# Sum of squares for the hidden layer norm: a PE transpose and a ScalarE accumulation replace the mean-weight matmul

A Trainium2 kernel in raw Bass, reviewed for correctness before it was run.

## The reference

~~~python
import numpy as np
import jax
import jax.numpy as jnp
def _softmax(x, axis=-1):
    return jax.nn.softmax(x, axis=axis)
def _gelu(x):
    return jax.nn.gelu(x, approximate=True)
def _silu(x):
    return jax.nn.silu(x)
def _sigmoid(x):
    return jax.nn.sigmoid(x)
def _layernorm(x, axis=-1, eps=1e-05):
    m = jnp.mean(x, axis=axis, keepdims=True)
    v = jnp.var(x, axis=axis, keepdims=True)
    return (x - m) / jnp.sqrt(v + eps)
def _scatter_add(tgt, idx, src, axis=0):
    return tgt.at[idx].add(src)
def _segment_sum(src, seg, n):
    return jax.ops.segment_sum(src, seg, n)
kernel_name = 'mk_adj_preln_d4_adj_r2_38aceb'
def setup_inputs(seed: int=0):
    np.random.seed(seed)
    _w = jnp.asarray
    def _rec_inputs():
        import jax
        import jax.numpy as jnp
        _gk = jax.random.key(seed)
        x = 7.22e-05 + 1 * jax.random.normal(jax.random.fold_in(_gk, 1), (128, 128, 256), jnp.float32)
        _w = (1.0 + jnp.arange(128, dtype=jnp.float32)) ** (-0.5)
        _w = _w / _w.mean()
        _pij = jnp.clip(0.03125 * _w[:, None] * _w[None, :], 0.0, 1.0)
        _a = jax.random.uniform(jax.random.fold_in(_gk, 2), (128, 128, 128)) < _pij
        _a = jnp.logical_or(_a, jnp.swapaxes(_a, -1, -2))
        _a = jnp.logical_or(_a, jnp.eye(128, dtype=bool))
        _af = _a.astype(jnp.float32)
        _af = _af * jax.random.uniform(jax.random.fold_in(_gk, 3), (128, 128, 128), jnp.float32, 0.05, 1)
        adj = _af
        return (x, adj)
    x, adj = _rec_inputs()
    def _L0_gnn_setup():
        import jax, jax.numpy as jnp
        import numpy as np
        EPS_LN = 1e-05
        def hypergraph_conv(x, adj, W, b):
            N, C, _ = adj.shape
            H = (adj != 0).astype(x.dtype)
            w = adj.reshape(N, -1)[:, :C]
            xw = jnp.einsum('ncd,hd->nch', x, W)
            Dn = jnp.einsum('nce,ne->nc', H, w)
            Dn = jnp.where(Dn > 0, 1.0 / Dn, 0.0)
            Be = H.sum(axis=1)
            Be = jnp.where(Be > 0, 1.0 / Be, 0.0)
            m = Be[:, :, None] * jnp.einsum('nce,nch->neh', H, xw)
            out = Dn[:, :, None] * jnp.einsum('nce,neh->nch', H, m)
            return out + b
        def layer_norm(x, g, b):
            mu = jnp.mean(x, axis=-1, keepdims=True)
            var = jnp.var(x, axis=-1, keepdims=True)
            return (x - mu) * jax.lax.rsqrt(var + EPS_LN) * g + b
        key = jax.random.key(seed)
        ks = jax.random.split(key, 4)
        N, C, Din, Dh, Dout = (16, 512, 256, 512, 256)
        x = jax.random.normal(ks[0], (N, C, Din), dtype=jnp.float32)
        adj = jax.random.uniform(ks[1], (N, C, C), dtype=jnp.float32, minval=0.1, maxval=1.0)
        W1 = jax.random.normal(ks[2], (Dh, Din), dtype=jnp.float32) * (1.0 / np.sqrt(Din))
        b1 = jnp.zeros((Dh,), dtype=jnp.float32)
        gamma = jnp.ones((Dh,), dtype=jnp.float32)
        beta = jnp.zeros((Dh,), dtype=jnp.float32)
        W2 = jax.random.normal(ks[3], (Dout, Dh), dtype=jnp.float32) * (1.0 / np.sqrt(Dh))
        b2 = jnp.zeros((Dout,), dtype=jnp.float32)
        return {'x': x, 'adj': adj, 'W1': W1, 'b1': b1, 'gamma': gamma, 'beta': beta, 'W2': W2, 'b2': b2}
    _L0_gnn_all = _L0_gnn_setup()
    _L0_gnn_in = {k: v for k, v in _L0_gnn_all.items() if k in ('W1', 'b1', 'gamma', 'beta', 'W2', 'b2')}
    del _L0_gnn_all
    def _L1_gnn_setup():
        import jax, jax.numpy as jnp
        import numpy as np
        IN_F = 256
        OUT_F = 256
        ALPHA = 0.2
        NEG_INF = -9000000000000000.0
        key = jax.random.key(seed)
        k1, k2, k3, k4 = jax.random.split(key, 4)
        B, S = (8, 1024)
        hidden_state = jax.random.normal(k1, (B, S, IN_F), dtype=jnp.float32)
        adjacent_matrix = jax.random.uniform(k2, (B, S, S), dtype=jnp.float32)
        bound = 1.0 / np.sqrt(IN_F)
        W = jax.random.uniform(k3, (IN_F, OUT_F), dtype=jnp.float32, minval=-bound, maxval=bound)
        a_bound = 1.414 * np.sqrt(6.0 / (2 * OUT_F + 1))
        a = jax.random.uniform(k4, (2 * OUT_F, 1), dtype=jnp.float32, minval=-a_bound, maxval=a_bound)
        return {'hidden_state': hidden_state, 'adjacent_matrix': adjacent_matrix, 'W': W, 'a': a}
    _L1_gnn_all = _L1_gnn_setup()
    _L1_gnn_in = {k: v for k, v in _L1_gnn_all.items() if k in ('W', 'a')}
    del _L1_gnn_all
    def _L2_gnn_setup():
        import jax, jax.numpy as jnp
        import numpy as np
        B, N, DIN, DOUT, K = (4, 1024, 256, 256, 3)
        key = jax.random.key(seed)
        ks = jax.random.split(key, 8)
        X = jax.random.normal(ks[0], (B, N, DIN), dtype=jnp.float32)
        A = jax.random.uniform(ks[1], (B, N, N), dtype=jnp.float32)
        Wv = jax.random.normal(ks[2], (DIN, DOUT), dtype=jnp.float32) * 0.02
        bv = jax.random.normal(ks[3], (DOUT,), dtype=jnp.float32) * 0.02
        aw = jax.random.normal(ks[4], (2 * DOUT, 1), dtype=jnp.float32) * 0.05
        ab = jax.random.normal(ks[5], (1,), dtype=jnp.float32) * 0.05
        Wk = jax.random.normal(ks[6], (K, DIN, DOUT), dtype=jnp.float32) * 0.02
        bk = jax.random.normal(ks[7], (K, DOUT), dtype=jnp.float32) * 0.02
        return {'X': X, 'A': A, 'Wv': Wv, 'bv': bv, 'aw': aw, 'ab': ab, 'Wk': Wk, 'bk': bk}
    _L2_gnn_all = _L2_gnn_setup()
    _L2_gnn_in = {k: v for k, v in _L2_gnn_all.items() if k in ('Wv', 'bv', 'aw', 'ab', 'Wk', 'bk')}
    del _L2_gnn_all
    def _L3_gnn_setup():
        import jax, jax.numpy as jnp
        import numpy as np
        IN_DIM = 256
        ATT_DIM = 64
        B, N = (4, 2048)
        key = jax.random.key(seed)
        k1, k2, k3, k4 = jax.random.split(key, 4)
        x = jax.random.normal(k1, (B, N, IN_DIM), dtype=jnp.float32)
        adj_matrix = (jax.random.uniform(k2, (B, N, N)) < 0.05).astype(jnp.float32)
        W_qk = jax.random.normal(k3, (2 * ATT_DIM, IN_DIM), dtype=jnp.float32) / np.sqrt(IN_DIM)
        W_v = jax.random.normal(k4, (IN_DIM, IN_DIM), dtype=jnp.float32) / np.sqrt(IN_DIM)
        return {'x': x, 'adj_matrix': adj_matrix, 'W_qk': W_qk, 'W_v': W_v}
    _L3_gnn_all = _L3_gnn_setup()
    _L3_gnn_in = {k: v for k, v in _L3_gnn_all.items() if k in ('W_qk', 'W_v')}
    del _L3_gnn_all
    return {'x': x, 'adj': adj, 'L0_gnn_W1': _L0_gnn_in['W1'], 'L0_gnn_b1': _L0_gnn_in['b1'], 'L0_gnn_gamma': _L0_gnn_in['gamma'], 'L0_gnn_beta': _L0_gnn_in['beta'], 'L0_gnn_W2': _L0_gnn_in['W2'], 'L0_gnn_b2': _L0_gnn_in['b2'], 'L1_gnn_W': _L1_gnn_in['W'], 'L1_gnn_a': _L1_gnn_in['a'], 'L2_gnn_Wv': _L2_gnn_in['Wv'], 'L2_gnn_bv': _L2_gnn_in['bv'], 'L2_gnn_aw': _L2_gnn_in['aw'], 'L2_gnn_ab': _L2_gnn_in['ab'], 'L2_gnn_Wk': _L2_gnn_in['Wk'], 'L2_gnn_bk': _L2_gnn_in['bk'], 'L3_gnn_W_qk': _L3_gnn_in['W_qk'], 'L3_gnn_W_v': _L3_gnn_in['W_v']}
def reference(x, adj, L0_gnn_W1, L0_gnn_b1, L0_gnn_gamma, L0_gnn_beta, L0_gnn_W2, L0_gnn_b2, L1_gnn_W, L1_gnn_a, L2_gnn_Wv, L2_gnn_bv, L2_gnn_aw, L2_gnn_ab, L2_gnn_Wk, L2_gnn_bk, L3_gnn_W_qk, L3_gnn_W_v):
    import jax
    import jax.numpy as jnp
    def _L0_gnn_ref(x, adj, W1, b1, gamma, beta, W2, b2):
        import jax, jax.numpy as jnp
        import numpy as np
        EPS_LN = 1e-05
        def hypergraph_conv(x, adj, W, b):
            N, C, _ = adj.shape
            H = (adj != 0).astype(x.dtype)
            w = adj.reshape(N, -1)[:, :C]
            xw = jnp.einsum('ncd,hd->nch', x, W)
            Dn = jnp.einsum('nce,ne->nc', H, w)
            Dn = jnp.where(Dn > 0, 1.0 / Dn, 0.0)
            Be = H.sum(axis=1)
            Be = jnp.where(Be > 0, 1.0 / Be, 0.0)
            m = Be[:, :, None] * jnp.einsum('nce,nch->neh', H, xw)
            out = Dn[:, :, None] * jnp.einsum('nce,neh->nch', H, m)
            return out + b
        def layer_norm(x, g, b):
            mu = jnp.mean(x, axis=-1, keepdims=True)
            var = jnp.var(x, axis=-1, keepdims=True)
            return (x - mu) * jax.lax.rsqrt(var + EPS_LN) * g + b
        h = jax.nn.relu(hypergraph_conv(x, adj, W1, b1))
        h = layer_norm(h, gamma, beta)
        y = hypergraph_conv(h, adj, W2, b2)
        return y + x
    def _L1_gnn_ref(hidden_state, adjacent_matrix, W, a):
        import jax, jax.numpy as jnp
        import numpy as np
        IN_F = 256
        OUT_F = 256
        ALPHA = 0.2
        NEG_INF = -9000000000000000.0
        Wh = jnp.einsum('bsi,io->bso', hidden_state, W)
        Wh1 = Wh @ a[:OUT_F, :]
        Wh2 = Wh @ a[OUT_F:, :]
        e = Wh1 + jnp.swapaxes(Wh2, 1, 2)
        e = jax.nn.leaky_relu(e, negative_slope=ALPHA)
        attention = jnp.where(adjacent_matrix > 0.5, e, NEG_INF)
        attention = jax.nn.softmax(attention, axis=1)
        h_prime = jnp.einsum('bst,bto->bso', attention, Wh)
        return jax.nn.elu(h_prime)
    def _L2_gnn_ref(X, A, Wv, bv, aw, ab, Wk, bk):
        import jax, jax.numpy as jnp
        import numpy as np
        B, N, DIN, DOUT, K = (4, 1024, 256, 256, 3)
        d = Wv.shape[1]
        Xw = X @ Wv + bv
        sj = Xw @ aw[:d, 0]
        si = Xw @ aw[d:, 0]
        e = jax.nn.leaky_relu(sj[:, None, :] + si[:, :, None] + ab[0], negative_slope=0.2)
        alpha_matrix = A * jnp.exp(e)
        transition = alpha_matrix / (jnp.sum(alpha_matrix, axis=-1, keepdims=True) + 1e-12)
        H = jnp.zeros(X.shape[:-1] + (d,), dtype=X.dtype)
        Xk = X
        for k in range(Wk.shape[0]):
            H = H + Xk @ Wk[k] + bk[k]
            Xk = jnp.einsum('bij,bjd->bid', transition, Xk)
        return jax.nn.relu(H)
    def _L3_gnn_ref(x, adj_matrix, W_qk, W_v):
        import jax, jax.numpy as jnp
        import numpy as np
        IN_DIM = 256
        ATT_DIM = 64
        B, N = (4, 2048)
        qk = jnp.einsum('bnd,ed->bne', x, W_qk)
        q, k = jnp.split(qk, 2, axis=-1)
        v = jnp.einsum('bnd,ed->bne', x, W_v)
        inv_scale = 1.0 / ATT_DIM ** 0.5
        scores = jnp.einsum('bnd,bmd->bnm', q, k) * inv_scale
        w = jnp.sum(scores * adj_matrix, axis=-1, keepdims=True)
        w = jax.nn.softmax(w, axis=1)
        return w * v
    h = jnp.maximum(_layernorm(x, axis=-1), 0.0)
    x = x + _L0_gnn_ref(h, adj, L0_gnn_W1, L0_gnn_b1, L0_gnn_gamma, L0_gnn_beta, L0_gnn_W2, L0_gnn_b2)
    h = jnp.maximum(_layernorm(x, axis=-1), 0.0)
    x = x + _L1_gnn_ref(h, adj, L1_gnn_W, L1_gnn_a)
    h = jnp.maximum(_layernorm(x, axis=-1), 0.0)
    x = x + _L2_gnn_ref(h, adj, L2_gnn_Wv, L2_gnn_bv, L2_gnn_aw, L2_gnn_ab, L2_gnn_Wk, L2_gnn_bk)
    h = jnp.maximum(_layernorm(x, axis=-1), 0.0)
    x = x + _L3_gnn_ref(h, adj, L3_gnn_W_qk, L3_gnn_W_v)
    return x
_drawn_inputs = setup_inputs
def setup_inputs(seed=0):
    import zlib
    import numpy as np
    out = dict(_drawn_inputs(seed))
    spreads = {'L0_gnn_b1': (0.0, 0.1),
     'L0_gnn_gamma': (1.0, 0.2),
     'L0_gnn_beta': (0.0, 0.1),
     'L0_gnn_b2': (0.0, 0.8)}
    factors = {'L1_gnn_a': 8.0,
     'L2_gnn_Wv': 8.0,
     'L2_gnn_bv': 8.0,
     'L2_gnn_aw': 8.0,
     'L2_gnn_Wk': 2.982,
     'L2_gnn_bk': 8.0,
     'L3_gnn_W_qk': 8.0,
     'L3_gnn_W_v': 8.0}
    for name, (base, spread) in spreads.items():
        noise = np.random.default_rng([zlib.crc32(name.encode()), seed]).standard_normal(out[name].shape)
        drawn = base * np.exp(spread * noise) if base else spread * noise
        out[name] = jnp.asarray(drawn.astype(out[name].dtype))
    for name, factor in factors.items():
        out[name] = (out[name] * factor).astype(out[name].dtype)
    return out
~~~

## The kernel before

This version passed the check below.

Parts that the change does not touch are left out, as marked.

~~~python
from contextlib import ExitStack
import concourse.bass as bass
from concourse import mybir
F32 = mybir.dt.float32
F32R = mybir.dt.float32r
ALU = mybir.AluOpType
ACT = mybir.ActivationFunctionType
AX_X = mybir.AxisListType.X
EPS_LN = 1e-5
EPS_SUM = 1e-12
SLOPE = 0.2
NEG_INF = -9.0e15
TINY = 1.2e-38
EMPTY = 1e-30
P = 128
class Round:
    def __init__(self, i, groups, G, steady=False):
        self.i, self.G, self.total, self.steady = i, G, groups * G, steady
        def has(n):
            return steady or 0 <= n < groups
        self.has = lambda d: has(i + d)
        self.has_next, self.has_front, self.has_mid = has(i + 1), has(i), has(i - 1)
# ... lines 23 to 35 left out
        return self._value(self.i, k)
    def mid(self, k):
        return self._value(self.i - 1, k)
    def late(self, k):
        return self._value(self.i - 2, k)
    def tail(self, k):
        return self._value(self.i - 3, k)
    def loads(self, n):
        return (n + 1) * 16
def wait(eng, sem, value):
    if value is not None:
        eng.wait_ge(sem, value)
def gnn_stack(nc, x, adjT, w1T, w2T, cols, rows, l1_w, l2_wv, l2_wk, wvT, wqkT, out):
    N, C, D = x.shape
    DH = w1T.shape[1]
    KC = D // P
    HC = DH // P
    G = 4
    GROUPS = N // G
    PAIRS = G // 2
    FIRST_STEADY = 4
    ATT = wqkT.shape[1] // 2
    assert C == P and G * C == 512 and GROUPS > FIRST_STEADY + 1
    K2, K1, K0, KALL = 0, D + 2, 2 * D + 2, 3 * D + 2
    R = {}
    at = 0
    for name, n in (("b2", D), ("a1", D), ("a2", D), ("aw1", D), ("aw2", D), ("bv", D), ("bk0", D), ("bk1", D),
                    ("bk2", D), ("ab", 1)):
        R[name] = (at, n)
        at += n
    ROWS = at
    with ExitStack() as ctx:
        def sb(name, *shape):
            return ctx.enter_context(nc.sbuf_tensor(name, [P, *shape], F32))
        def split(name, *shape):
            return [ctx.enter_context(nc.sbuf_tensor(f"{name}_{part}", [P, *shape], F32R)) for part in ("hi", "lo")]
        def sem(name):
            return ctx.enter_context(nc.semaphore(name))
        ps = ctx.enter_context(nc.psum_tensor("ps", [P, 8, 512], F32))
        ident = sb("ident", P)
        ones = sb("ones", P)
        mean_w = sb("mean_w", P)
        c0 = sb("c0", 6)
# ... lines 79 to 92 left out
        adj_l = sb("adj_l", G, C)
        inc_T = sb("inc_T", G, C)
        cnt = sb("cnt", 2, G)
        binc_T = sb("binc_T", G, C + 1)
        pen = sb("pen", G, C)
        stats = sb("stats", 4, G, 6)
        mv = sb("mv", 4, G, 2)
        var_e = sb("var_e", 5, G)
        rs = sb("rs", 5, G)
        h0 = sb("h0", G, D)
        xb = sb("xb", G, D)
        res0 = sb("res0", G, D)
        deg = sb("deg", 3, G)
        s_sb = sb("s_sb", G, C)
        gt = sb("gt", G, C)
        nmr = sb("nmr", 2, G)
        yTs = split("yT", KC, G * C)
        hT = sb("hT", HC, G * C)
        hTs = split("hT", HC, G * C)
        sq = sb("sq", HC, G * C)
        hst = sb("hst", G)
        hmean = sb("hmean", 2, G)
        z = sb("z", G, D)
        x1 = sb("x1", G, D)
        h = sb("h", G, D)
        h1Ts = split("h1T", G, KC, C)
        wh12 = sb("wh12", G, 2)
        q = sb("q", G, C)
        qmax = sb("qmax", G)
        pT = sb("pT", G, C)
        unread = sb("unread", 6, G)
        zsum = sb("zsum", G)
        rz = sb("rz", G)
        wh = sb("wh", G, D)
        el = sb("el", G, D)
        x2 = sb("x2", G, D)
        h2Ts = split("h2T", G, KC, C)
        p2 = sb("p2", G, D + 1)
        sij = sb("sij", G, 2)
        sjc = sb("sjc", 2, G)
        zb = sb("zb", G, C)
        alT = sb("alT", G, C)
        p10 = sb("p10", G, 2 * D)
# ... lines 136 to 153 left out
            return flat[:, at:at + n].rearrange(f"p ({dims}) -> p {dims}", **dict(zip(dims.split()[:-1], sizes)))
        raw_w1 = stage(x2, 0, "c n", KC, DH)
        raw_w2 = stage(x4, 0, "c n", HC, D)
        w2c = stage(x3, 0, "c n", HC, D)
        raw_l1 = stage(p10, 0, "c n", KC, D)
        raw_wv = stage(alT, 0, "c n", KC, D)
        raw_wk = stage(vqk, 0, "k c n", 3, KC, D)
        raw_l3 = stage(x3n, 0, "c n", KC, D + 2 * ATT)
        raw_rows = stage(p10, 4 * D, "n", 4 * D)[0:1]
        raw_bv = stage(el, 0, "n", D)[0:1]
        raw_bk = stage(el, D, "n", D)[0:3]
        bv_rep = stage(zb, 0, "n", D)
        scrap = stage(zb, D, "n", D)
        names = """
        x_loaded adj_f_loaded adj_m_loaded adj_l_loaded stored
        rows_loaded cols_loaded w1_loaded w2_loaded b2_loaded l1_loaded wv_loaded wk_loaded l3_loaded
        consts_made pool_zero rows_used table_loaded w1_ready w2_scaled w2_bias w2_mean w2_centred w2_hi w2_ready
        weights_hi weights_lo q_scaled a_spread aw_spread dotted cols_hi cols_ready
        counted inv_b binc_ready pen_ready x_read
        st0 ag0 h0_ready var0 rs0_ready xb_ready
        s_ready s_copied deg_a deg_b deg_ready rd_spread gt_ready nm0 nmr_ready filled res0_ready
        yT_ready yT_copied yT_lo u_ready hT_ready hT_hi hT_lo sq_step sq_half sq_done hsums_ready zr_ready hst_ready hm_a hvar_ready vare_h rsh_ready z_ready
        c2_ready x1_ready st1 ag1 h1_ready var1 rs1_ready
        h1T_ready h1T_copied h1T_lo wh_ready wh_kept wh12_ready b1_spread q_ready lz lr_ready pT_ready rz_ready pT_scaled
        att_ready el_ready ea_ready x2_ready
        st2 ag2 h2_ready var2 rs2_ready h2T_ready h2T_copied h2T_lo p2_ready p2_copied sij_ready sjc_a sjc_ready b2_spread zb_ready zb5_ready eb_ready al_ready
        p10_ready p10_copied ap_ready rsum_a rsum_ready z1_ready p0b_ready az_ready vb_ready relu_ready x3_ready x3_moved
        st3 ag3 h3_ready var3 rs3_ready h3T_ready h3T_copied h3T_lo vqk_ready vqk_copied ak_ready qak_ready w_ready
        wT_ready wmax_ready wex_ready wz_ready wn_ready wback_ready wcol_ready vw_ready x4_ready
        """.split()
        S = {n: sem(n) for n in names}
        BANK = {"u": (0, 4, 3, 2), "y": (0, 7), "s": (4, 5), "d": (0,), "c2": (6, 5), "h1": (7, 1), "wh": (2, 3, 4,
                5), "b1": (6,), "att": (1, 5), "h2": (4, 3), "p2": (4, 5, 6, 7), "p10": (7, 6, 7, 6), "b2": (5,),
                "z": (1, 2, 3, 4), "ap": (0, 1, 2, 3), "az": (0, 3), "h3": (0, 5), "vqk": (4, 1, 6, 7), "ak": (6,),
                "row": (1,), "turn": (7,)}
        def bank(name, k=0):
            return ps[:, BANK[name][k], :]
        def bank_pair(name, g):
            return ps[:, BANK[name][g // 2], (g % 2) * D:(g % 2 + 1) * D]
        def four(name):
            b = BANK[name]
            return ps[:, b[0]:b[3] + 1:b[1] - b[0]]
        def rounds(eng, body, first=None):
# ... lines 197 to 255 left out
        def _(pe):
            def product(dst, lhsT, rhs, chunks):
                for c in range(chunks):
                    last = pe.matmul(dst, lhsT(c), rhs(c), start=(c == 0), stop=(c == chunks - 1))
# ... lines 260 to 273 left out
            def row_sum(dst, col, rhs):
                product(dst, lambda c: col(c).broadcast_to((P, P)), rhs, HC).then_inc(S["w2_bias"], 1)
            def first_weights(r):
                pe.wait_ge(S["cols_loaded"], 16)
                pe.wait_ge(S["w2_loaded"], 16)
                pe.wait_ge(S["hT_hi"], r.front(1))
                row_sum(ps[:, 0, 0:D], lambda c: cols_sb[:, 2, c:c + 1], lambda c: raw_w2[:, c, :])
            def first_mean(r):
# ... lines 282 to 290 left out
            def second_rows(r):
                pe.wait_ge(S["yT_lo"], r.front(G))
                pe.wait_ge(S["w2_centred"], HC)
                spread_rows(ps[:, 6, :], raw_rows[:, 2 * D:4 * D]).then_inc(S["aw_spread"], 1)
                spread_rows(ps[:, 7, 0:D], raw_bk).then_inc(S["aw_spread"], 1)
                spread_rows(ps[:, 7, D:2 * D], raw_bv).then_inc(S["aw_spread"], 1)
            def next_s(r, b):
                if b == 0:
                    wait(pe, S["vqk_copied"], r.late(1))
                    if not r.has_late:
                        wait(pe, S["z_ready"], r.front(G))
                elif b == 1:
                    wait(pe, S["x1_ready"], r.front(G))
                for g in (2 * b, 2 * b + 1):
                    pe.wait_ge(S["binc_ready"], r.next(g + 1))
                    product(bank("s", b)[:, (g % 2) * (C + 1):(g % 2 + 1) * (C + 1)],
                            lambda c: inc_T[:, g, :], lambda c: binc_T[:, g, :], 1).then_inc(S["s_ready"], 1)
            def spread(dst, col):
                return pe.transpose(dst, col.broadcast_to((P, P)), ident[:])
# ... lines 310 to 317 left out
            def next_y(r, c):
# ... lines 319 to 325 left out
                for g in range(G):
                    pe.wait_ge(S["h0_ready"], r.next(g + 1))
                    last = product(bank("y", c)[:, g * C:(g + 1) * C], lambda k: h0[:, g, c * P:(c + 1) * P],
                                   lambda k: gt[:, g, :], 1)
                last.then_inc(S["yT_ready"], 2)
            def front_w1(r, hc):
                if not r.steady and r.i == 0:
                    pe.wait_ge(S["w1_ready"], 1)
                pe.wait_ge(S["yT_copied"], r.front(G))
                if hc == 0:
                    wait(pe, S["yT_lo"], r.front(2))
                elif hc == 1:
                    wait(pe, S["wh_kept"], r.mid(3))
# ... lines 339 to 346 left out
                split_product(bank("u", hc), lambda a, c: w1s[a][:, c, hc * P:(hc + 1) * P],
                              lambda b, c: yTs[b][:, c, :], KC,
                              1, (S["yT_lo"], r.front(G))).then_inc(S["u_ready"], 1)
            def late_h3(r, b):
                if b == 0:
                    wait(pe, S["hT_hi"], r.front(1))
                    if not r.has_front:
                        wait(pe, S["vb_ready"], r.late(2))
# ... lines 355 to 359 left out
            def mid_h2(r, b):
                if b == 0:
                    wait(pe, S["hT_hi"], r.front(2))
                    if not r.has_front:
                        wait(pe, S["wh_kept"], r.mid(3))
                elif b == 1:
                    wait(pe, S["hT_hi"], r.front(3))
                    if not r.has_front:
                        wait(pe, S["vb_ready"], r.late(G))
                transposes(S["h2_ready"], r.mid, "h2", S["h2T_ready"], b)
            def front_h1(r, b):
                if b == 0:
                    wait(pe, S["wcol_ready"], r.tail(G))
                    if not r.has_tail:
                        wait(pe, S["p10_copied"], r.mid(3))
                        if not r.has_mid:
                            wait(pe, S["yT_lo"], r.front(G))
                elif b == 1:
                    wait(pe, S["vqk_copied"], r.late(2))
                    if not r.has_late:
                        wait(pe, S["z1_ready"], r.mid(2))
                        if not r.has_mid:
                            wait(pe, S["z_ready"], r.front(1))
                transposes(S["h1_ready"], r.front, "h1", S["h1T_ready"], b)
            def transposes(h_ready, value, name, ready, b):
# ... lines 385 to 408 left out
            def mid_p10(r, g):
# ... lines 410 to 412 left out
                if g == 0:
                    wait(pe, S["yT_lo"], r.front(G))
                    if not r.has_front:
                        wait(pe, S["vqk_copied"], r.tail(G))
# ... lines 417 to 437 left out
            def front_w2(r, g):
                if not r.steady and r.i == 0:
                    pe.wait_ge(S["w2_ready"], 3)
                if g == 0:
                    wait(pe, S["wex_ready"], r.tail(G))
                    if not r.has_tail:
                        wait(pe, S["x2_ready"], r.mid(2))
                elif g == 1:
                    wait(pe, S["hT_ready"], r.front(G))
                elif g == 2:
                    wait(pe, S["h2T_lo"], r.mid(G))
                    if not r.has_mid:
                        wait(pe, S["hT_hi"], r.front(3))
                elif g == 3:
                    wait(pe, S["p2_copied"], r.mid(1))
                    if not r.has_mid:
                        wait(pe, S["hT_hi"], r.front(2))
                pe.wait_ge(S["hT_hi"], r.front(G))
                high_passes(*z_product(g))
            def front_w2_low(r, g):
                pe.wait_ge(S["hT_lo"], r.front(G))
                low_pass(*z_product(g)).then_inc(S["zr_ready"], 1)
            def front_sums(r, g):
                pe.wait_ge(S["sq_done"], r.front(G))
                product(bank("z", g)[:, D + 2:D + 3], lambda c: sq[:, 0, g * C:(g + 1) * C],
                        lambda c: mean_w[:, 0:1], 1).then_inc(S["hsums_ready"], 1)
            def mid_ap(r, g):
                pe.wait_ge(S["al_ready"], r.mid(G))
                pe.wait_ge(S["p2_copied"], r.mid(g + 1))
                if g == 0:
                    wait(pe, S["h3T_lo"], r.late(2))
                    if not r.has_late:
                        wait(pe, S["hT_hi"], r.front(1))
                elif g == 1:
                    wait(pe, S["z_ready"], r.front(1))
                    if not r.has_front:
                        wait(pe, S["wex_ready"], r.tail(G))
                elif g == 2:
                    wait(pe, S["z_ready"], r.front(2))
                    if not r.has_front:
                        wait(pe, S["wh_kept"], r.mid(1))
                elif g == 3:
                    wait(pe, S["z_ready"], r.front(3))
                    if not r.has_front:
                        wait(pe, S["h2T_lo"], r.mid(G))
                product(bank("ap", g)[:, 0:D + 1], lambda c: alT[:, g, :], lambda c: p2[:, g, :],
                        1).then_inc(S["ap_ready"], 1)
            def late_vqk(r, g):
                if not r.steady and r.i == 2:
                    pe.wait_ge(S["weights_lo"], 5)
                if g == 0:
                    wait(pe, S["z_ready"], r.front(G))
                    if not r.has_front:
                        wait(pe, S["p2_copied"], r.mid(1))
# ... lines 492 to 509 left out
            def front_c2(r, g):
                if g == 0:
                    wait(pe, S["p10_copied"], r.mid(2))
                elif g == 2:
                    wait(pe, S["h3T_lo"], r.late(G))
                    if not r.has_late:
                        wait(pe, S["zb_ready"], r.mid(G))
                        if not r.has_mid:
                            wait(pe, S["deg_ready"], r.front(G))
                pe.wait_ge(S["z_ready"], r.front(g + 1))
                product(bank_pair("c2", g), lambda c: gt[:, g, :],
                        lambda c: z[:, g, :], 1).then_inc(S["c2_ready"], 1)
            def mid_az(r, g):
                pe.wait_ge(S["z1_ready"], r.mid(g + 1))
# ... lines 524 to 529 left out
                product(bank_pair("az", g), lambda c: alT[:, g, :],
                        lambda c: p1[:, g, :], 1).then_inc(S["az_ready"], 1)
            def front_wh(r, g):
                if not r.steady and r.i == 0:
                    pe.wait_ge(S["weights_lo"], 1)
                    pe.wait_ge(S["cols_ready"], 5)
                if g == 0:
                    wait(pe, S["z1_ready"], r.mid(3))
                    if not r.has_mid:
                        wait(pe, S["z_ready"], r.front(2))
                elif g == 1:
                    wait(pe, S["z1_ready"], r.mid(G))
                    if not r.has_mid:
                        wait(pe, S["z_ready"], r.front(3))
                elif g == 2:
                    wait(pe, S["deg_ready"], r.next(G))
# ... lines 546 to 565 left out
            def front_att(r, g):
# ... lines 567 to 572 left out
                product(bank_pair("att", g), lambda c: pT[:, g, :],
                        lambda c: wh[:, g, :], 1).then_inc(S["att_ready"], 1)
            def late_ak(r):
                pe.wait_ge(S["vqk_copied"], r.late(G))
# ... lines 577 to 584 left out
            def tail_row(r):
                pe.wait_ge(S["w_ready"], r.tail(G))
                wait(pe, S["x2_ready"], r.mid(2))
                if not r.has_mid:
                    wait(pe, S["vqk_copied"], r.tail(2))
                pe.transpose(bank("row")[0:G, 0:C], wrow[:], ident[:]).then_inc(S["wT_ready"], G)
            def tail_turn(r):
                pe.wait_ge(S["wn_ready"], r.tail(G))
                wait(pe, S["p10_copied"], r.mid(3))
                if not r.has_mid:
                    wait(pe, S["vqk_copied"], r.tail(G))
                pe.transpose(bank("turn")[:, 0:G], wex[0:G, :], ident[0:G, 0:G]).then_inc(S["wback_ready"], G)
            def body(r):
                if r.has_front:
# ... lines 599 to 707 left out
            rounds(pe, body, first)
        @block.scalar
        def _(act):
            def scaled(dst, src, scale):
                return act.activation(dst, src, ACT.Copy, scale=scale)
            def copy_vqk(r, g):
                if g == 0:
                    wait(act, S["vw_ready"], r.tail(2 if r.has_mid else G))
                act.wait_ge(S["rs3_ready"], r.late(G))
                act.wait_ge(S["vqk_ready"], r.late(g + 1))
                scaled(vqk[:, g, :], bank("vqk", g)[:, 0:D + 2 * ATT], rs[:, 3, g:g + 1]).then_inc(S["vqk_copied"], 1)
            def square(r, k):
                act.wait_ge(S["hT_ready"], r.front(2 * k + 2))
                act.activation(sq[:, 2 * k:2 * k + 2, :], hT[:, 2 * k:2 * k + 2, :],
                               ACT.Square).then_inc(S["sq_step"], G // 2)
            def copy_u(r, hc):
                act.wait_ge(S["u_ready"], r.front(hc + 1))
                kinds = [(hT, "hT_ready"), (hTs[0], "hT_hi")]
                for dst, ready in kinds[::-1] if hc == HC - 1 else kinds:
                    act.activation(dst[:, hc, :], bank("u", hc), ACT.Relu,
                                   bias=cols_sb[:, 0, hc:hc + 1]).then_inc(S[ready], 1)
            def tail_exp(r):
                act.wait_ge(S["wmax_ready"], r.tail(G))
                act.activation(wex[0:G, :], bank("row")[0:G, 0:C], ACT.Exp, bias=wsm[0:G, 0:1],
                               accum_out=wsm[0:G, 1:2]).then_inc(S["wex_ready"], G)
            def copy_h2T(r, b):
                act.wait_ge(S["h2T_ready"], r.mid(2 * b + 2))
                act.activation(h2Ts[0][:, 2 * b:2 * b + 2], bank("h2", b), ACT.Relu).then_inc(S["h2T_copied"], 2)
            def copy_h1T(r, b):
                act.wait_ge(S["h1T_ready"], r.front(2 * b + 2))
                act.activation(h1Ts[0][:, 2 * b:2 * b + 2], bank("h1", b), ACT.Relu).then_inc(S["h1T_copied"], 2)
            def weigh(r, b):
                act.wait_ge(S["wcol_ready"], r.tail(G))
                if r.steady or r.i > 3:
                    act.wait_ge(S["stored"], r.loads(r.i - 4))
                for g in (2 * b, 2 * b + 1):
                    scaled(x4[:, g, :], vqk[:, g, 0:D], wcol[:, g:g + 1]).then_inc(S["vw_ready"], 1)
            def copy_p2(r, g):
                act.wait_ge(S["sij_ready"], r.mid(G))
                scaled(p2[:, g, 0:D], bank("p2", g)[:, 0:D], rs[:, 2, g:g + 1]).then_inc(S["p2_copied"], 1)
            def exp_edges(r, b):
                act.wait_ge(S["sjc_ready"], r.mid(G))
                act.wait_ge(S["b2_spread"], r.mid(G))
                for g in (2 * b, 2 * b + 1):
                    act.activation(zb[:, g, :], bank("b2")[:, g * C:(g + 1) * C], ACT.Exp, bias=sjc[:, 1, g:g + 1],
                                   scale=SLOPE).then_inc(S["zb5_ready"], 1)
                for g in (2 * b, 2 * b + 1):
                    act.activation(bank("b2")[:, g * C:(g + 1) * C], bank("b2")[:, g * C:(g + 1) * C], ACT.Exp,
                                   bias=sjc[:, 0, g:g + 1]).then_inc(S["eb_ready"], 1)
            def keep_x3(r):
                wait(act, S["x4_ready"], r.tail(G))
                act.wait_ge(S["x3_ready"], r.late(G))
                act.activation(x3[:], x3n[:], ACT.Copy).then_inc(S["x3_moved"], G)
            def norm_x(r, b):
                act.wait_ge(S["nmr_ready"], r.next(G))
                wait(act, S["res0_ready"], r.front(G))
                for g in (2 * b, 2 * b + 1):
                    act.activation(h0[:, g, :], x_in[:, g, :], ACT.Relu, bias=nmr[:, 1, g:g + 1],
                                   scale=rs[:, 0, g:g + 1]).then_inc(S["h0_ready"], 1)
            def copy_s(r, b):
                act.wait_ge(S["s_ready"], r.next(2 * b + 2))
                act.activation(s_sb[:, 2 * b:2 * b + 2, :],
                               bank("s", b)[:, 0:2 * (C + 1)].rearrange("p (g c) -> p g c", g=2)[:, :, 0:C],
                               ACT.Copy).then_inc(S["s_copied"], 2)
            def relu_p0(r):
                act.wait_ge(S["vb_ready"], r.mid(G))
# ... lines 774 to 778 left out
            def softmax(r, b):
                act.wait_ge(S["lr_ready"], r.front(2 * b + 2))
                for g in (2 * b, 2 * b + 1):
                    act.activation(pT[:, g, :], pT[:, g, :], ACT.Exp, bias=qmax[:, g:g + 1],
                                   accum_out=zsum[:, g:g + 1]).then_inc(S["pT_ready"], 1)
            def elu_exp(r, b):
                act.wait_ge(S["ea_ready"], r.front(2 * b + 2))
# ... lines 786 to 789 left out
            def copy_yT(r, c):
                act.wait_ge(S["yT_ready"], r.next(2 * c + 2))
                act.activation(yTs[0][:, c, :], bank("y", c), ACT.Copy).then_inc(S["yT_copied"], 2)
            def copy_p10(r, g):
                wait(act, S["x3_ready"], r.late(G))
# ... lines 795 to 797 left out
            def body(r):
# ... lines 799 to 802 left out
                if r.has_mid:
                    copy_h2T(r, 0)
                if r.has_front:
                    copy_u(r, 3)
                if r.has_mid:
                    copy_h2T(r, 1)
                    copy_p10(r, 0)
                if r.has_tail:
                    tail_exp(r)
                if r.has_front:
                    square(r, 0)
                    square(r, 1)
                if not r.steady and r.i == 0:
                    wide_hi()
                if r.has_mid:
                    copy_p2(r, 0)
                    copy_p2(r, 1)
                    copy_p2(r, 2)
                    copy_p2(r, 3)
                    exp_edges(r, 0)
                    exp_edges(r, 1)
                if r.has_late:
                    copy_h3T(r, 0)
                if r.has_mid:
                    copy_p10(r, 1)
                    copy_p10(r, 2)
                if r.has_late:
                    copy_h3T(r, 1)
                if r.has_tail:
                    weigh(r, 0)
                    weigh(r, 1)
                if r.has_late:
                    copy_vqk(r, 0)
                if r.has_mid:
                    copy_p10(r, 3)
                if r.has_next:
                    copy_s(r, 0)
                if r.has_late:
                    copy_vqk(r, 1)
                if r.has_front:
                    copy_h1T(r, 0)
                if r.has_next:
                    copy_s(r, 1)
# ... lines 846 to 875 left out
            def w1_hi():
                act.wait_ge(S["w1_loaded"], 16)
                act.activation(w1s[0][:], raw_w1, ACT.Copy).then_inc(S["weights_hi"], 1)
            def l1_hi():
                act.wait_ge(S["l1_loaded"], 16)
                act.activation(wl1s[0][:, :, 0:D], raw_l1, ACT.Copy).then_inc(S["weights_hi"], 1)
            def wide_hi():
                act.wait_ge(S["wk_loaded"], 48)
                for k, at in enumerate((K2, K1, K0)):
                    act.activation(wl2s[0][:, :, at:at + D], raw_wk[:, k], ACT.Copy).then_inc(S["weights_hi"], 1)
                act.wait_ge(S["l3_loaded"], 32)
                act.activation(wl3s[0][:, :, 0:D], raw_l3[:, :, 0:D], ACT.Copy).then_inc(S["weights_hi"], 1)
                scaled(raw_l3[:, :, D:D + ATT], raw_l3[:, :, D:D + ATT], float(ATT) ** -0.5).then_inc(S["q_scaled"], 1)
                act.wait_ge(S["q_scaled"], 1)
                act.activation(wl3s[0][:, :, D:], raw_l3[:, :, D:], ACT.Copy).then_inc(S["weights_hi"], 1)
            act.wait_ge(S["consts_made"], 1)
            act.activation(c0[:, 5:6], ones[:, 0:1], ACT.Exp).then_inc(S["table_loaded"], 1)
# ... lines 893 to 903 left out
        def _(pool):
# ... lines 905 to 909 left out
            def front_lo(r, hc):
                pool.wait_ge(S["hT_hi"], r.front(hc + 1))
                pool.wait_ge(S["hT_ready"], r.front(hc + 1))
                pool.tensor_tensor(hTs[1][:, hc, :], hT[:, hc, :], hTs[0][:, hc, :],
                                   ALU.subtract).then_inc(S["hT_lo"], 1)
            def add_squares(r, k):
                pool.wait_ge(S["sq_step"], r.front(2 * k + 2))
                pool.tensor_tensor(sq[:, 2 * k, :], sq[:, 2 * k, :], sq[:, 2 * k + 1, :],
                                   ALU.add).then_inc(S["sq_half"], G // 2)
            def join_squares(r):
                pool.wait_ge(S["sq_half"], r.front(G))
                pool.tensor_tensor(sq[:, 0, :], sq[:, 0, :], sq[:, 2, :], ALU.add).then_inc(S["sq_done"], G)
            def add_x4(r, b):
                s = slice(2 * b, 2 * b + 2)
# ... lines 924 to 956 left out
            def constants():
                pool.memset(ones[:], 1.0).then_inc(S["consts_made"], 1)
                pool.memset(ident[:], 0.0).then_inc(S["pool_zero"], 1)
                pool.wait_ge(S["pool_zero"], 1)
                pool.affine_select(ident[:], ident[:], [[-1, P]], ALU.not_equal, 1.0, base=0,
# ... lines 962 to 1032 left out
        def _(dve):
# ... lines 1034 to 1073 left out
            def second_dots():
# ... lines 1075 to 1092 left out
                dve.tensor_tensor(wl1s[1][:, :, D:D + 2], att_cols[:, :, 0:2], wl1s[0][:, :, D:D + 2],
                                  ALU.subtract).then_inc(S["cols_ready"], 1)
                dve.tensor_tensor(wl2s[1][:, :, K2 + D:K2 + D + 2], att_cols[:, :, 2:4],
                                  wl2s[0][:, :, K2 + D:K2 + D + 2], ALU.subtract).then_inc(S["cols_ready"], 1)
                dve.tensor_tensor(c0[:, 3:4], c0[:, 3:4], c0[:, 2:3], ALU.add).then_inc(S["cols_ready"], 1)
                dve.wait_ge(S["cols_ready"], 4)
                dve.memset(c0[:, 4:5], 0.0).then_inc(S["cols_ready"], 1)
            def first_low(r, hc):
                dve.wait_ge(S["hT_hi"], r.front(hc + 1))
                dve.wait_ge(S["hT_ready"], r.front(hc + 1))
                low(hTs, (slice(None), hc), hT[:, hc, :]).then_inc(S["hT_lo"], 1)
            def moments(layer, src, value, st, ag, before=None, tail=None):
                for g in range(G + 2):
# ... lines 1106 to 1121 left out
            def centred(layer, src, dst, value, st, ag, done, before=None):
                def tail(g):
                    dve.wait_ge(ag, value(g + 1))
                    dve.tensor_scalar(dst[:, g, :], src[:, g, :], mv[:, layer, g, 0:1], None, ALU.subtract, ALU.add,
                                      accum_out=unread[:, layer, g:g + 1]).then_inc(done, 1)
                moments(layer, src, value, st, ag, before, tail)
            def next_count(r):
                dve.wait_ge(S["adj_f_loaded"], r.loads(r.i + 1))
                for g in range(G):
                    dve.tensor_scalar(inc_T[:, g, :], adj_f[:, g, :], 0.0, EMPTY, ALU.not_equal, ALU.add,
                                      accum_out=cnt[:, 0, g:g + 1]).then_inc(S["counted"], 1)
                dve.tensor_reduce(binc_T[:, :, C:C + 1], adj_f[:, :, 0:1], AX_X, ALU.max).then_inc(S["x_read"], G)
            def next_inverse(r):
                dve.wait_ge(S["counted"], r.next(G))
                dve.reciprocal(cnt[:, 1, :], cnt[:, 0, :]).then_inc(S["inv_b"], G)
            def next_binc(r):
                dve.wait_ge(S["inv_b"], r.next(G))
                dve.wait_ge(S["x_read"], r.next(G))
                for g in range(G):
                    dve.tensor_scalar(binc_T[:, g, 0:C], inc_T[:, g, :], cnt[:, 1, g:g + 1], None, ALU.mult, ALU.add,
                                      accum_out=unread[:, 0, g:g + 1]).then_inc(S["binc_ready"], 1)
            def next_moments(r):
                dve.wait_ge(S["x_loaded"], r.loads(r.i + 1))
# ... lines 1145 to 1180 left out
            def mid_columns(r):
# ... lines 1182 to 1186 left out
                dve.tensor_scalar(sjc[:, 0, :], sij[:, :, 0], c0[:, 3:4], None, ALU.add, ALU.add,
                                  accum_out=unread[:, 4, 0:1]).then_inc(S["sjc_a"], G)
                dve.wait_ge(S["sjc_a"], r.mid(G))
                dve.tensor_scalar(sjc[:, 1, :], sjc[:, 0, :], SLOPE, None, ALU.mult, ALU.add,
                                  accum_out=unread[:, 4, 1:2]).then_inc(S["sjc_ready"], G)
            def mid_edges(r):
                dve.wait_ge(S["zb5_ready"], r.mid(G))
                dve.wait_ge(S["eb_ready"], r.mid(G))
                dve.tensor_tensor(zb[:], bank("b2").rearrange("p (g c) -> p g c", g=G), zb[:],
                                  ALU.max).then_inc(S["zb_ready"], G)
            def z1_scale(r):
                dve.wait_ge(S["ap_ready"], r.mid(G))
                dve.tensor_scalar(rsum[:, 0, :], four("ap")[:, :, D], EPS_SUM, None, ALU.add).then_inc(S["rsum_a"], G)
                dve.wait_ge(S["rsum_a"], r.mid(G))
                dve.reciprocal(rsum[:, 1, :], rsum[:, 0, :]).then_inc(S["rsum_ready"], G)
            def mid_z1(r, g):
                dve.wait_ge(S["rsum_ready"], r.mid(G))
                dve.wait_ge(S["p10_copied"], r.mid(g + 1))
                dve.scalar_tensor_tensor(p1[:, g, :], bank("ap", g)[:, 0:D], rsum[:, 1, g:g + 1], p1[:, g, :], ALU.mult,
                                         ALU.add).then_inc(S["z1_ready"], 1)
            def front_variance(r):
                dve.wait_ge(S["hsums_ready"], r.front(G))
                dve.wait_ge(S["zr_ready"], r.front(G))
                dve.tensor_copy(hst[:], four("z")[:, :, D]).then_inc(S["hst_ready"], G)
                dve.wait_ge(S["hst_ready"], r.front(G))
                dve.tensor_tensor(hmean[:, 0, :], four("z")[:, :, D], hst[:], ALU.mult).then_inc(S["hm_a"], G)
                dve.wait_ge(S["hm_a"], r.front(G))
                dve.tensor_tensor(hmean[:, 1, :], four("z")[:, :, D + 2], hmean[:, 0, :],
                                  ALU.subtract).then_inc(S["hvar_ready"], G)
            def front_z(r, b):
                dve.wait_ge(S["rsh_ready"], r.front(G))
                for g in (2 * b, 2 * b + 1):
                    dve.scalar_tensor_tensor(z[:, g, :], bank("z", g)[:, 0:D],
                                             rs[:, 4, g:g + 1], bw[:], ALU.mult, ALU.add).then_inc(S["z_ready"], 1)
            def front_ln1(r):
                wait(dve, S["h3T_ready"], r.late(G))
                def residual(g):
                    if g % 2 == 0:
                        dve.wait_ge(S["res0_ready"], r.front(g + 2))
                        dve.wait_ge(S["c2_ready"], r.front(g + 2))
                        dve.tensor_tensor(x1[:, g:g + 2, :], bank("c2", g // 2).rearrange("p (g d) -> p g d", g=2),
                                          res0[:, g:g + 2, :], ALU.add).then_inc(S["x1_ready"], 2)
                        dve.wait_ge(S["x1_ready"], r.front(g + 2))
                centred(1, x1, h, r.front, S["st1"], S["ag1"], S["h1_ready"], residual)
            def mid_vb(r, b):
                for g in (2 * b, 2 * b + 1):
                    dve.wait_ge(S["p0b_ready"], r.mid(2 * (g // 2) + 2))
                    dve.wait_ge(S["az_ready"], r.mid(2 * (g // 2) + 2))
                    dve.scalar_tensor_tensor(p0[:, g, :], bank_pair("az", g),
                                             rsum[:, 1, g:g + 1], p0[:, g, :], ALU.mult,
# ... lines 1237 to 1261 left out
            def front_scale(r, b):
                dve.wait_ge(S["rz_ready"], r.front(2 * b + 2))
                for g in (2 * b, 2 * b + 1):
                    dve.tensor_scalar(pT[:, g, :], pT[:, g, :], rz[:, g:g + 1], None, ALU.mult, ALU.add,
                                      accum_out=unread[:, 5, g:g + 1]).then_inc(S["pT_scaled"], 1)
            def tail_weights(r):
                dve.wait_ge(S["ak_ready"], r.tail(G))
# ... lines 1269 to 1280 left out
            SPLIT_PAIR = "p (g c n) -> p g c n"
# ... lines 1282 to 1289 left out
            def tail_norm(r):
# ... lines 1291 to 1293 left out
                dve.tensor_scalar(wex[0:G, :], wex[0:G, :], wsm[0:G, 2:3], None, ALU.mult, ALU.add,
                                  accum_out=wsm[0:G, 3:4]).then_inc(S["wn_ready"], G)
            def mid_ln2(r):
                dve.wait_ge(S["x2_ready"], r.mid(G))
# ... lines 1298 to 1415 left out
def kernel(**inputs):
# ... lines 1417 to 1439 left out
    for name, v in laid_out.items():
        v = _np.ascontiguousarray(v)
        arrays[f"in_{name}"] = v
        args.append(nc.dram_tensor(f"in_{name}", v.shape, _mybir.dt.from_np(v.dtype), kind="ExternalInput").ap())
    args.append(nc.dram_tensor("out_x", a["x"].shape, _mybir.dt.float32, kind="ExternalOutput").ap())
# ... lines 1445 to 1448 left out
~~~

## The change

The sum over hidden features of the squared activations was a one-column matmul of `sq` against `mean_w`. It now becomes a PE transpose of the already joined squares into spare columns of each `z` bank. ScalarE then reduces it with a scaled `Copy` whose `accum_out` gives the mean square in `hsq`. VectorE no longer waits for the squares before it starts on the mean: it reads the mean column once `zr_ready` is complete, and needs `hsq` only for the final subtraction.

~~~diff
--- before.py
+++ after.py
@@ -53,8 +53,9 @@
     G = 4
     GROUPS = N // G
     PAIRS = G // 2
     FIRST_STEADY = 4
+    SQ = 512 - P
     ATT = wqkT.shape[1] // 2
     assert C == P and G * C == 512 and GROUPS > FIRST_STEADY + 1
     K2, K1, K0, KALL = 0, D + 2, 2 * D + 2, 3 * D + 2
     R = {}
@@ -110,8 +111,9 @@
         hT = sb("hT", HC, G * C)
         hTs = split("hT", HC, G * C)
         sq = sb("sq", HC, G * C)
         hst = sb("hst", G)
+        hsq = sb("hsq", G)
         hmean = sb("hmean", 2, G)
         z = sb("z", G, D)
         x1 = sb("x1", G, D)
         h = sb("h", G, D)
@@ -171,9 +173,9 @@
         weights_hi weights_lo q_scaled a_spread aw_spread dotted cols_hi cols_ready
         counted inv_b binc_ready pen_ready x_read
         st0 ag0 h0_ready var0 rs0_ready xb_ready
         s_ready s_copied deg_a deg_b deg_ready rd_spread gt_ready nm0 nmr_ready filled res0_ready
-        yT_ready yT_copied yT_lo u_ready hT_ready hT_hi hT_lo sq_step sq_half sq_done hsums_ready zr_ready hst_ready hm_a hvar_ready vare_h rsh_ready z_ready
+        yT_ready yT_copied yT_lo u_ready hT_ready hT_hi hT_lo sq_step sq_half sq_done hsums_ready hsq_ready zr_ready hst_ready hm_a hvar_ready vare_h rsh_ready z_ready
         c2_ready x1_ready st1 ag1 h1_ready var1 rs1_ready
         h1T_ready h1T_copied h1T_lo wh_ready wh_kept wh12_ready b1_spread q_ready lz lr_ready pT_ready rz_ready pT_scaled
         att_ready el_ready ea_ready x2_ready
         st2 ag2 h2_ready var2 rs2_ready h2T_ready h2T_copied h2T_lo p2_ready p2_copied sij_ready sjc_a sjc_ready b2_spread zb_ready zb5_ready eb_ready al_ready
@@ -458,10 +460,10 @@
                 pe.wait_ge(S["hT_lo"], r.front(G))
                 low_pass(*z_product(g)).then_inc(S["zr_ready"], 1)
             def front_sums(r, g):
                 pe.wait_ge(S["sq_done"], r.front(G))
-                product(bank("z", g)[:, D + 2:D + 3], lambda c: sq[:, 0, g * C:(g + 1) * C],
-                        lambda c: mean_w[:, 0:1], 1).then_inc(S["hsums_ready"], 1)
+                pe.transpose(bank("z", g)[:, SQ:SQ + P], sq[:, 0, g * C:(g + 1) * C],
+                             ident[:]).then_inc(S["hsums_ready"], 1)
             def mid_ap(r, g):
                 pe.wait_ge(S["al_ready"], r.mid(G))
                 pe.wait_ge(S["p2_copied"], r.mid(g + 1))
                 if g == 0:
@@ -725,8 +727,12 @@
                 kinds = [(hT, "hT_ready"), (hTs[0], "hT_hi")]
                 for dst, ready in kinds[::-1] if hc == HC - 1 else kinds:
                     act.activation(dst[:, hc, :], bank("u", hc), ACT.Relu,
                                    bias=cols_sb[:, 0, hc:hc + 1]).then_inc(S[ready], 1)
+            def sum_squares(r, g):
+                act.wait_ge(S["hsums_ready"], r.front(g + 1))
+                act.activation(bank("z", g)[:, SQ:SQ + P], bank("z", g)[:, SQ:SQ + P], ACT.Copy, scale=1.0 / DH,
+                               accum_out=hsq[:, g:g + 1]).then_inc(S["hsq_ready"], 1)
             def tail_exp(r):
                 act.wait_ge(S["wmax_ready"], r.tail(G))
                 act.activation(wex[0:G, :], bank("row")[0:G, 0:C], ACT.Exp, bias=wsm[0:G, 0:1],
                                accum_out=wsm[0:G, 1:2]).then_inc(S["wex_ready"], G)
@@ -820,8 +826,13 @@
                     copy_p2(r, 2)
                     copy_p2(r, 3)
                     exp_edges(r, 0)
                     exp_edges(r, 1)
+                if r.has_front:
+                    sum_squares(r, 0)
+                    sum_squares(r, 1)
+                    sum_squares(r, 2)
+                    sum_squares(r, 3)
                 if r.has_late:
                     copy_h3T(r, 0)
                 if r.has_mid:
                     copy_p10(r, 1)
@@ -1204,16 +1215,15 @@
                 dve.wait_ge(S["p10_copied"], r.mid(g + 1))
                 dve.scalar_tensor_tensor(p1[:, g, :], bank("ap", g)[:, 0:D], rsum[:, 1, g:g + 1], p1[:, g, :], ALU.mult,
                                          ALU.add).then_inc(S["z1_ready"], 1)
             def front_variance(r):
-                dve.wait_ge(S["hsums_ready"], r.front(G))
                 dve.wait_ge(S["zr_ready"], r.front(G))
                 dve.tensor_copy(hst[:], four("z")[:, :, D]).then_inc(S["hst_ready"], G)
                 dve.wait_ge(S["hst_ready"], r.front(G))
                 dve.tensor_tensor(hmean[:, 0, :], four("z")[:, :, D], hst[:], ALU.mult).then_inc(S["hm_a"], G)
                 dve.wait_ge(S["hm_a"], r.front(G))
-                dve.tensor_tensor(hmean[:, 1, :], four("z")[:, :, D + 2], hmean[:, 0, :],
-                                  ALU.subtract).then_inc(S["hvar_ready"], G)
+                dve.wait_ge(S["hsq_ready"], r.front(G))
+                dve.tensor_tensor(hmean[:, 1, :], hsq[:], hmean[:, 0, :], ALU.subtract).then_inc(S["hvar_ready"], G)
             def front_z(r, b):
                 dve.wait_ge(S["rsh_ready"], r.front(G))
                 for g in (2 * b, 2 * b + 1):
                     dve.scalar_tensor_tensor(z[:, g, :], bank("z", g)[:, 0:D],
~~~

## The check

The check is the build for the chip, then a run in the instruction-level simulator with its race detector on. The run must end, and the outputs must be finite and agree with the reference within bounds. The ways it can end:

A. it passes
B. a data race: two accesses to the same memory (SBUF, PSUM or DRAM) that nothing orders, a PSUM bank conflict among them
C. a semaphore race: a wait that different increments can meet, or an increment or clear that is not ordered with a wait and can change what the wait sees
D. deadlock or hang: instructions wait on each other for ever, whether the build finds the cycle, the simulator stops, or the run times out
E. NaN or inf turns up in an output or on the way
F. wrong values: finite, but they differ from the reference by more than the check allows
G. a read of memory that was never written or still holds another tile's data, or an access out of bounds
H. the build refuses the kernel: no space, an operand or instruction that the hardware rules do not allow, or a check of the builder such as low-precision accumulation
I. the chip stops the program with an error

## The review, before the run

**Least trusted place: the shared `z` banks (1, 2, 3, 4).** Each bank now has two PE producers and two different readers.
- PE writes the product, then `zr_ready`. VectorE reads column D through `four("z")[:, :, D]`.
- PE writes the transpose at columns 384:512, then `hsums_ready`. ScalarE reads and rewrites those columns.

The bytes are disjoint, but the bank is the same on all four quadrants. The Trainium skill's PSUM page says that two engines in one bank and quadrant collide even at disjoint columns, reads included.

The old `front_variance` opened with `dve.wait_ge(S["hsums_ready"], r.front(G))` and the `zr_ready` wait. VectorE therefore entered the banks only after both PE producers had finished. The new code keeps only `zr_ready` before `tensor_copy(hst...)` and the following multiply.

The PE body is left out, so both orders need checking.
- **Transposes after the low passes.** This is the likely order. The old sum used `start=True`, which would have cleared the written bits between the high and low passes, and the bank-release waits sit in `front_w2`. `zr_ready` at 4(i+1) then says nothing about the transposes, at least not the one for g=3. VectorE reads banks 1 to 4 while PE may be writing 384:512 of one of them.
- **A transpose before its product or low pass.** ScalarE waits only for `hsums_ready` and can enter the bank while PE still writes the product.

In the likely order there is a second unordered pair. `sum_squares` on ScalarE and the two VectorE reads of column D have no wait between them. `hsq_ready` is taken only after both reads have been issued and protects only `hmean[:, 1, :]`. Timing may keep the accesses apart, because `sq_done` comes late from Pool, but no visible semaphore does.

The surrounding code keeps whole-bank order. `mid_vb` waits for both halves of an `az` bank, and `copy_p2` waits for `sij_ready` of all four graphs before touching `p2`. A hidden VectorE wait on later PE work could close the PE pair, but not obviously the ScalarE pair.

**Checked and found safe**
- Columns: SQ = 384, ending at 512. The product and its mean column sit near 0:258, so no bytes overlap and no bank is overrun.
- Bank reuse: `mid_ap`, `late_vqk` and other later users wait for `z_ready` or something behind it. That follows `hvar_ready` and so `hsq_ready` at G. `front_z` also follows it.
- Counts: `hsums_ready` and `hsq_ready` each gain 4 per front round. The waits are `front(g+1)` and `front(G)`, with one incrementing engine each.
- `sq` reuse: the next `copy_u` needs a later PE product, so the next `square` follows the transpose.
- Initialisation: the transpose fills all 128 partitions and 128 columns, and `hsq` is written in full.
- Values: `sq[:, 0]` already holds the four chunks joined. Scaling by 1/512 and summing 128 transposed values equals the old product.
- Operand rules: the transpose is fp32 to fp32, and the in-place ScalarE PSUM write is fp32, as in `exp_edges`.
- Space: `hsq` adds 16 bytes per partition, and there is one more semaphore among roughly 155.

**Deadlock**
ScalarE now blocks on PE after `exp_edges` and before `copy_h3T`. `front_w2(3)` needs `p2_copied`, which comes earlier on ScalarE. `mid_ap(0)` needs `h3T_lo`, which comes later, so a `mid_ap(0)` ahead of `front_sums` would hang. `mid_ap(1)` needs `z_ready`, so the `mid_ap` group most likely follows the sums. On VectorE, `zr_ready` already depended on `sij_ready`, which puts `mid_columns` before `front_variance`. A hang looks unlikely.

Chances: A 22%, B 63%, C 2%, D 6%, E 1%, F 3%, G 1%, H 1%, I 1%.

Forecast: B

## The result

The version failed with a data race.

~~~text
PsumBankConflict: PSUM bank conflict (core 0): DVE READ(ps) and the earlier Activation WRITE(ps) both use PSUM bank 1, partitions 0-31, and nothing orders them: the earlier instruction is Activation instruction #28 and engine DVE is only synchronized with Activation instructions through #21. Two engines may not access one 2048-byte PSUM bank within the same 32-partition quadrant at the same time, reads included and whether or not their bytes overlap (here partitions 0-127 on Activation and 0-127 on DVE): the bank is one single-ported RAM per partition and the hardware does not arbitrate. On trn2 the NEFF runs to completion and NRT reports TRAINIUM_NC_ERROR_TYPE_PSUM_COLLISION (NRT_EXEC_COMPLETED_WITH_ERR, code 1004), a colliding read can return corrupted data and a colliding Activation or DVE write is mostly dropped; measured for every pairing of a PE write, an Activation read or write and a DVE read or write in one block, clean across quadrants and across banks. Order the two with a semaphore wait, or put them on different banks. (neuron-cc's scheduler fences such pairs, in a pass concourse does not run; Tile serializes the accesses to each PSUM bank.)
Prior Instruction I-2786 : ACT Activation wait:S[hsums_ready]>=1 out=[dt.float32@ps_set+896:[[4096, 128], [1, 128]], dt.float32@hsq_set:[[4, 128], [1, 1]]] in=[dt.float32@ps_set+896:[[4096, 128], [1, 128]], 0, 0.001953125, 0] func=ActivationFunctionType.Copy  update:S[hsq_ready]++1
Current Instruction I-4251 : DVE TensorCopy out=[dt.float32@hst_set:[[4, 128], [1, 4]]] in=[dt.float32@ps_set+768:[[4096, 128], [512, 4]]]  update:S[hst_ready]+=4
~~~

## The repair

A later version passed the same check. Against the failing version:

~~~diff
--- before.py
+++ after.py
@@ -1210,24 +1210,24 @@
                 dve.tensor_scalar(rsum[:, 0, :], four("ap")[:, :, D], EPS_SUM, None, ALU.add).then_inc(S["rsum_a"], G)
                 dve.wait_ge(S["rsum_a"], r.mid(G))
                 dve.reciprocal(rsum[:, 1, :], rsum[:, 0, :]).then_inc(S["rsum_ready"], G)
             def mid_z1(r, g):
                 dve.wait_ge(S["rsum_ready"], r.mid(G))
                 dve.wait_ge(S["p10_copied"], r.mid(g + 1))
                 dve.scalar_tensor_tensor(p1[:, g, :], bank("ap", g)[:, 0:D], rsum[:, 1, g:g + 1], p1[:, g, :], ALU.mult,
                                          ALU.add).then_inc(S["z1_ready"], 1)
             def front_variance(r):
+                dve.wait_ge(S["hsq_ready"], r.front(G))
                 dve.wait_ge(S["zr_ready"], r.front(G))
                 dve.tensor_copy(hst[:], four("z")[:, :, D]).then_inc(S["hst_ready"], G)
                 dve.wait_ge(S["hst_ready"], r.front(G))
                 dve.tensor_tensor(hmean[:, 0, :], four("z")[:, :, D], hst[:], ALU.mult).then_inc(S["hm_a"], G)
                 dve.wait_ge(S["hm_a"], r.front(G))
-                dve.wait_ge(S["hsq_ready"], r.front(G))
                 dve.tensor_tensor(hmean[:, 1, :], hsq[:], hmean[:, 0, :], ALU.subtract).then_inc(S["hvar_ready"], G)
             def front_z(r, b):
                 dve.wait_ge(S["rsh_ready"], r.front(G))
                 for g in (2 * b, 2 * b + 1):
                     dve.scalar_tensor_tensor(z[:, g, :], bank("z", g)[:, 0:D],
                                              rs[:, 4, g:g + 1], bw[:], ALU.mult, ALU.add).then_inc(S["z_ready"], 1)
             def front_ln1(r):
                 wait(dve, S["h3T_ready"], r.late(G))
                 def residual(g):
~~~

## Which parts matter

Each of these was run through the same check:

- only the part of the repair at lines 1219 to 1219 (from `dve.wait_ge(S["zr_ready"], r.front(G))`) of the failing version: passed the check
- only the part of the repair at lines 1224 to 1224 (from `dve.wait_ge(S["hsq_ready"], r.front(G))`) of the failing version: failed with a data race, as before

## Why

**The lines.** `sum_squares` makes ScalarE a new user of the four `z` banks while they hold `z`. It reads and rewrites `bank("z", g)[:, SQ:SQ + P]` once `hsums_ready` reaches `r.front(g + 1)`, then increments `hsq_ready`. The change also took `dve.wait_ge(S["hsums_ready"], r.front(G))` out of `front_variance`. It placed `dve.wait_ge(S["hsq_ready"], r.front(G))` below both VectorE reads of `four("z")[:, :, D]`.

The first of those reads, `dve.tensor_copy(hst[:], ...)`, now follows only `zr_ready`. PE increments that semaphore after the product's low pass. It does not carry the completion of `sum_squares`, and no other wait does either.

**The addresses.** With P = 128, SQ is 512 − 128 = 384. In the tool's `ps_set+896`, 896 = 512 + 384, which is bank 1, column 384. In `ps_set+768` with step 512 and count 4, 768 = 512 + 256, which is column D of banks 1, 2, 3 and 4. The bytes are disjoint, but bank 1 is shared over all 128 partitions.

The Activation instruction writes `hsq_set` at offset 0, so g = 0. Its wait, `S[hsums_ready]>=1`, fits the first front round, since the counter gains 4 per round.

**The order.** The tool says VectorE knows of Activation only through #21, while the access is #28. The code order fits this. If only activations are counted, the six of `wide_hi` lie between `square(r, 1)` and `sum_squares(r, 0)` in round 0. Then #21 is `square(r, 1)`. VectorE would know of the squares but not of the reduction that follows them. The numbering rule is not shown, so this match is an inference.

**The repair.** The inserted `dve.wait_ge(S["hsq_ready"], r.front(G))` at the top of `front_variance` passes the check alone. At G, all four `sum_squares` of the round are complete. Each of them waited for its transpose, so all four transposes are complete too. `zr_ready` still covers the product. VectorE then enters the banks after both other engines have finished. This is a real ordering and a cure, not a silencing of the check. The multiply into `hmean[:, 0, :]`, the second early read, is covered as well.

Removing the lower `hsq_ready` wait is only tidying. That part alone still fails. With the upper wait in place, the lower one is a repeat that is already satisfied.

The price is that VectorE no longer starts on the mean before the squares are reduced.

**Not settled.** The PE order of `front_sums` and `front_w2_low` is not shown. It is therefore open whether a PE transpose could also have met the VectorE read in the failing version; the tool reported a single pair. No run shows whether the two accesses overlapped in time.

## On a chip

It can do harm on a chip if the two accesses overlap: the Trainium skill's PSUM page measures ScalarE against VectorE in one bank and quadrant, disjoint columns included, as a collision with status 1004, mostly wrong data for colliding reads and mostly dropped writes, except that a write colliding only with a read landed intact. Here the column D means in `hst` or `hmean`, or the squares summed into `hsq`, could be corrupted. That this kernel's timing makes them overlap on silicon was not run.

## The review in hindsight

The forecast was right. The deciding step is "`sum_squares` on ScalarE and the two VectorE reads of column D have no wait between them", together with the note that `hsq_ready` "is taken only after both reads have been issued". The tool names that pair.

There is a flaw of ranking. The review put the PE transpose against VectorE first, and introduced the real pair with "In the likely order there is a second unordered pair". The ScalarE pair does not depend on PE's order. `zr_ready` is a PE increment and `sum_squares` waits for PE, so no placement of the transposes among the low passes orders the ScalarE access before the VectorE read. The printed lines of `front_w2_low`, `sum_squares` and `front_variance` show this; the hidden PE body could order the ScalarE access before the VectorE read only by making PE wait for `hsq_ready` or later ScalarE work before `zr_ready`.

The other worry, that ScalarE could enter a bank while PE still writes the product, was not borne out. The repaired version passes and changes only VectorE's waits.

## What to carry to other kernels

When a change gives an engine new work in a PSUM bank, list every engine that touches that bank and order them by bank and quadrant, not by column. Make the new user wait for the accesses that come before it, and put the wait for its completion before the next access by any other engine in that bank and quadrant, not just before the first use of its result. When a wait is moved down or dropped to start work early, check what else it ordered: here a wait for a value in SBUF also had to guard the bank that value was computed from.
